# A change to a kernel

A Trainium2 kernel in raw Bass. Each change is traced through the code before it is run; then its result is given, and at the end why.

## The inputs

The reference program's inputs, by name, type and shape:

~~~text
x: float32 [4, 512, 512]
ctx_1024: float32 [4, 512, 256]
mask_BxS2_bf1: bool [4, 512]
L0_attn_Wq_w: float32 [512, 512]
L0_attn_Wq_b: float32 [512]
L0_attn_Wk_w: float32 [32, 512]
L0_attn_Wk_b: float32 [32]
L0_attn_Wv_w: float32 [32, 512]
L0_attn_Wv_b: float32 [32]
L0_xattn_Wq: float32 [128, 256]
L0_xattn_bq: float32 [128]
L0_xattn_Wk: float32 [128, 256]
L0_xattn_bk: float32 [128]
L0_ffn_gate_up_packed: int32 [2816, 64]
L0_ffn_gate_up_scales: float16 [4, 2816]
L0_ffn_down_packed: int32 [512, 176]
L0_ffn_down_scales: float16 [11, 512]
L1_attn_Wqkv_w: float32 [1536, 512]
L1_attn_Wqkv_b: float32 [1536]
L1_attn_out_w: float32 [512, 512]
L1_attn_out_b: float32 [512]
L1_xattn_Wq: float32 [512, 2048]
L1_xattn_Wk: float32 [256, 1024]
L1_xattn_Wv: float32 [256, 1024]
L1_xattn_Wo: float32 [2048, 512]
L1_ffn_Wr: float32 [32, 512]
L1_ffn_U: float32 [32, 512, 16]
L1_ffn_V: float32 [32, 16, 512]
L1_ffn_attr: float32 [32, 32]
L1_ffn_Wa: float32 [1, 32]
~~~

## The kernel

This version passes the check below. Parts that the changes do not touch are left out, as marked.

~~~python
from contextlib import ExitStack
import concourse.bass as bass
from concourse import mybir
P = 128
F32 = mybir.dt.float32
F32R = mybir.dt.float32r
BF16 = mybir.dt.bfloat16
F16 = mybir.dt.float16
I32 = mybir.dt.int32
U32 = mybir.dt.uint32
U8 = mybir.dt.uint8
ALU = mybir.AluOpType
ACT = mybir.ActivationFunctionType
AX = mybir.AxisListType
B, S, D = 4, 512, 512
QT = S // P
T = B * QT
KC = D // P
TOK = B * S
NH, HD = 16, 32
C = 256
CC = C // P
class State:
# ... lines 24 to 35 left out
    def sems(self, *names):
        return [self.sem(n) for n in names]
def tensors(nc, stack):
    def sb(name, shape, dt):
        return stack.enter_context(nc.sbuf_tensor(name, shape, dt))
    def ps(name, shape, dt=F32):
        return stack.enter_context(nc.psum_tensor(name, shape, dt))
    return sb, ps
def reached(eng, sem, count):
    if not (isinstance(count, int) and count <= 0):
        eng.wait_ge(sem, count)
def setup(st, x_in):
    nc = st.nc
    x_loaded, zeroed, made = st.sems("x_loaded", "ident_zeroed", "ident_made")
# ... lines 50 to 64 left out
class Preparation:
    def __init__(self, st, loads, jobs, fills):
        self.st, self.loads, self.jobs, self.fills, self.banks = st, loads, jobs, fills, []
        self.loaded, self.filled, self.turned, self.hi_done, self.lo_done = st.sems(
            "w_loaded", "w_filled", "w_turned", "w_hi", "w_lo")
# ... lines 70 to 77 left out
    def turn(self, pe, j):
        sources, hi, lo = self.jobs[j]
        bank = self.banks[j % len(self.banks)]
        if j == 0:
            pe.wait_ge(self.loaded, 16 * len(self.loads))
        if j >= len(self.banks):
            pe.wait_ge(self.lo_done, j - len(self.banks) + 1)
        at = 0
        for s in sources:
            rows, cols = s.shape
            last = pe.transpose(bank[0:cols, at:at + rows], s, self.st.ident[0:rows, 0:rows])
            at += rows
        last.then_inc(self.turned, 1)
# ... lines 91 to 99 left out
    def take_hi(self, act, j):
        v, hi, lo = self.view(j)
        if j == 0 and self.fills:
            act.wait_ge(self.filled, len(self.fills))
        act.wait_ge(self.turned, j + 1)
        act.activation(hi, v, ACT.Copy).then_inc(self.hi_done, 1)
    def take_lo(self, dve, j):
        v, hi, lo = self.view(j)
        if j == 0 and self.fills:
            dve.wait_ge(self.filled, len(self.fills))
        dve.wait_ge(self.hi_done, j + 1)
        dve.tensor_tensor(lo, v, hi.bitcast(F32), ALU.subtract).then_inc(self.lo_done, 1)
# ... lines 112 to 132 left out
def norm_to_features(st, name, loads=(), jobs=(), fills=()):
    nc = st.nc
    R = 4
    var_ready, std_ready, chain, xn_ready, turned, hi_done, bank_free = st.sems(
        "var_ready", "std_ready", "norm_chain", "xn_ready", "x_turned", "xT_hi_done", "x_bank_free")
    prep = Preparation(st, loads, jobs, fills)
    with ExitStack() as stack:
        sb, ps = tensors(nc, stack)
# ... lines 141 to 145 left out
        with nc.Block() as block:
# ... lines 147 to 155 left out
            def _(dve):
# ... lines 157 to 160 left out
                def normalise(t):
                    if t >= R:
                        dve.wait_ge(bank_free, t - R + 1)
                    dve.tensor_scalar(xn[t % R][:], st.x[:, t, :], mv[:, 3, t:t + 1], mv[:, 4, t:t + 1], ALU.mult,
                                      ALU.add).then_inc(xn_ready, 1)
# ... lines 166 to 194 left out
def project(st, name, wT_hi, wT_lo, bias, kinds, q_dram, k_dram, v, vh):
# ... lines 196 to 206 left out
    with ExitStack() as stack:
        sb, ps = tensors(nc, stack)
# ... lines 209 to 213 left out
        with nc.Block() as block:
            @block.tensor
            def _(pe):
                pe.sem_inc(v_turned, 2)
# ... lines 218 to 242 left out
            def _(act):
                act.sem_inc(vT_ready, 2)
# ... lines 245 to 257 left out
            def _(dve):
                dve.sem_inc(lo_done, NQK)
                dve.sem_inc(v_read, 1)
# ... lines 261 to 275 left out
            def _(sp):
                for s in range(2):
                    sp.sem_inc(stored[s], 32)
                with sp.Fori(0, B) as b:
                    for f in range(NQK):
# ... lines 281 to 283 left out
                        for part, tile in enumerate((hi, lo)):
                            sp.dma_start(dram[part, f0 * P:f0 * P + n, bass.ds(b * S, S)], tile[f % 2][0:n, :].bitcast(F32))\
                                .then_inc(stored[f % 2], 16)
                for s in range(2):
                    sp.wait_ge(stored[s], 32 * (B * in_slot[s] + 1))
def attend(st, name, q_dram, k_dram, v, per_head, out):
    nc = st.nc
# ... lines 291 to 326 stand in the diff
            with eng.Fori(1, N // R - 1) as j:
                for s in range(R):
# ... lines 329 to 334 stand in the diff
                def load(i, s):
                    b, h = i // NH, i % NH
                    cols, rows = bass.ds(b * S, S), bass.ds(h * HD, HD)
                    krows = rows if per_head else slice(0, HD)
                    sp.dma_start(qs[s][0:HD, :].bitcast(F32), q_dram[0, rows, cols]).then_inc(loaded[s], 16)
                    sp.dma_start(qs[s][HD:3 * HD, :].bitcast(F32), q_dram[:, rows, cols]).then_inc(loaded[s], 16)
                    sp.dma_start(ks[s][0:2 * HD, :].bitcast(F32), k_dram[:, krows, cols]).then_inc(loaded[s], 16)
                    sp.dma_start(ks[s][2 * HD:3 * HD, :].bitcast(F32), k_dram[0, krows, cols]).then_inc(loaded[s], 16)
                for s in range(R):
                    load(s, s)
                with sp.Fori(1, N // R) as j:
                    for s in range(R):
                        i = R * j + s
                        sp.wait_ge(scored, 2 * (i - R + 1))
                        load(i, s)
            @block.tensor
            def _(pe):
                def maxes(i, s, half):
                    if half == 0:
                        pe.wait_ge(loaded[s], 64 // R * (i - s) + 64)
                    pe.wait_ge(max_read, 2 * i + half + 1)
                    for q in range(2):
                        c = (2 * half + q) * P
# ... lines 358 to 368 stand in the diff
                    pe.wait_ge(exp_done, 2 * i + half + 1)
                    for kt in (2 * half, 2 * half + 1):
# ... lines 371 to 563 stand in the diff
    nc = st.nc
    kinds = ["q"] * KC + ["k", "v"]
    q_dram = nc.dram_tensor("l0_q", (2, D, TOK), F32).ap()
    k_dram = nc.dram_tensor("l0_k", (2, HD, TOK), F32).ap()
    with ExitStack() as outer:
        sb, _ = tensors(nc, outer)
# ... lines 570 to 575 stand in the diff
            with ExitStack() as loading:
                sb, _ = tensors(nc, loading)
                wq = sb("l0_wq", [P, KC, D], F32)
                wkv = sb("l0_wkv", [HD, 2, D], F32)
                loads = [(wq[:], Wq_w.rearrange("(f p) d -> p f d", p=P)),
                         (wkv[:, 0, :], Wk_w), (wkv[:, 1, :], Wv_w),
                         (bias[:, 0:KC], Wq_b.rearrange("(f p) -> p f", p=P)),
                         (bias[0:HD, KC:KC + 1], column(Wk_b)), (bias[0:HD, KC + 1:KC + 2], column(Wv_b))]
                jobs = [([wq[:, f, c * P:(c + 1) * P] for f in range(KC)],
                         wT_hi[:, c, 0:D], wT_lo[:, c, 0:D]) for c in range(KC)]
                jobs += [([wkv[:, n, c * P:(c + 1) * P]], wT_hi[:, c, D + n * P:D + n * P + HD],
                          wT_lo[:, c, D + n * P:D + n * P + HD]) for c in range(KC) for n in range(2)]
# ... lines 588 to 591 left out
def load_context(st, ctx_in, ctxT_hi, ctxT_lo, more_loads, more_jobs, name):
    with ExitStack() as stack:
        sb, _ = tensors(st.nc, stack)
# ... lines 595 to 598 left out
                for b in range(B) for c in range(CC)]
        norm_to_features(st, name, loads, jobs + more_jobs)
def feature_attention(st, ctx_in, Wq, bq, Wk, bk):
    nc = st.nc
# ... lines 603 to 608 stand in the diff
        wT_lo = sb("fa_wT_lo", [P, CC, 2 * P], F32R)
        bias = sb("fa_bias", [P, 2], F32)
        with ExitStack() as loading:
# ... lines 612 to 622 left out
        rden = sb("fa_rden", [P, QT], F32)
# ... lines 624 to 627 left out
        turn = [ps(f"fa_turn{n}", [P, 512]) for n in range(2)]
        worked, work_read, hi_done, scored, nmax_ready, exp_done, rden_done, prob_ready, turned, att_hi, turn_read = \
            st.sems("worked", "work_read", "hi_done", "scored", "nmax_ready", "exp_done", "rden_done", "prob_ready",
# ... lines 631 to 635 left out
        with nc.Block() as block:
            @block.tensor
            def _(pe):
# ... lines 639 to 649 left out
                def energies(b):
                    pe.wait_ge(work_read, qk_use(b, 1) + 1)
                    for q in range(QT):
# ... lines 653 to 655 left out
                        last.then_inc(scored, 1)
                def turn_attention(b):
                    pe.wait_ge(prob_ready, b + 1)
                    for k in range(QT):
# ... lines 660 to 664 left out
                        last.then_inc(turned, 1)
                def mix(b, t):
# ... lines 667 to 686 left out
            def _(act):
# ... lines 688 to 698 left out
                for b in range(B):
                    for k in range(QT):
                        act.wait_ge(turned, QT * b + k + 1)
                        act.activation(attT_hi[:, k, :], turn[k % 2][:], ACT.Copy).then_inc(att_hi, 1)
# ... lines 703 to 706 left out
            def _(dve):
                def take_qk(b):
                    for n in range(2):
                        dve.wait_ge(hi_done, 2 * b + n + 1)
                        dve.scalar_tensor_tensor(lo[n][:], work[n][:], bias[:, n:n + 1], hi[n][:].bitcast(F32),
                                                 ALU.add, ALU.subtract).then_inc(work_read, 1)
                def maxima(b):
                    if b:
                        dve.wait_ge(exp_done, QT * b)
                    for q in range(QT):
                        dve.wait_ge(scored, QT * b + q + 1)
                        dve.tensor_reduce(nmax[:, q:q + 1], energy[:, q, :], AX.X, ALU.max, negate=True)\
                            .then_inc(nmax_ready, 1)
                def normalise(b):
                    dve.wait_ge(exp_done, QT * b + QT)
                    if b:
                        dve.wait_ge(prob_ready, b)
                    dve.reciprocal(rden[:], den[:]).then_inc(rden_done, 1)
                    dve.wait_ge(rden_done, b + 1)
                    for q in range(QT):
                        last = dve.tensor_scalar(prob[:, q, :], prob[:, q, :], rden[:, q:q + 1], None, ALU.mult)
                    last.then_inc(prob_ready, 1)
# ... lines 729 to 735 left out
                for b in range(B):
                    for k in range(QT):
                        dve.wait_ge(att_hi, QT * b + k + 1)
                        dve.tensor_tensor(attT_lo[:, k, :], turn[k % 2][:], attT_hi[:, k, :].bitcast(F32),
                                          ALU.subtract).then_inc(turn_read, 1)
# ... lines 741 to 748 left out
def turn_scales(nc, st, scale, gate_up_scales, down_scales, weights):
    NC = scale.shape[2]
    with ExitStack() as stack:
        sb, ps = tensors(nc, stack)
# ... lines 753 to 758 left out
        s32_ready, s_turned = st.sems("s32_ready", "s_turned")
        with nc.Block() as block:
# ... lines 761 to 771 left out
            def _(dve):
# ... lines 773 to 777 left out
                for row, by in enumerate((4.0, -1.0)):
                    dve.tensor_scalar(scale[:, row, :, 0:2, :], gu, by, None, ALU.mult)
                    dve.tensor_scalar(scale[:, row, :, 2, :], dn, by, None, ALU.mult)
def packed_ffn(st, gate_up_packed, gate_up_scales, down_packed, down_scales):
    nc = st.nc
    I = gate_up_packed.shape[0] // 2
    NC = I // P
    WORDS = D // 8
# ... lines 786 to 791 stand in the diff
        csc = sb("ffn_csc", [P, 2, 3 * KC], F32)
        turn_scales(nc, st, scale, gate_up_scales, down_scales,
                    [(packed[:], gate_up_packed.rearrange("(f p) w -> p f w", p=P)),
# ... lines 795 to 808 left out
        turn = [ps(f"ffn_turn{s}", [P, 512]) for s in range(2)]
# ... lines 810 to 812 left out
        mag_in, mag_ready, sgn_ready, csc_ready, f_ready, scaled, w_ready, turned, w_hi, turn_read = st.sems(
            "mag_in", "mag_ready", "sgn_ready", "csc_ready", "f_ready", "scaled", "w_ready", "turned",
            "w_hi", "turn_read")
        gu_done, silu_done, h_ready, h_hi_done, h_lo_done, y_done, y_read, y_zero, sq_done, ms_ready, rms_ready = \
            st.sems("gu_done", "silu_done", "h_ready", "h_hi_done", "h_lo_done", "y_done", "y_read", "y_zero",
# ... lines 818 to 824 left out
        with nc.Block() as block:
# ... lines 826 to 829 left out
            def _(pe):
                def turn_weights(c, n):
# ... lines 832 to 836 left out
                    last.then_inc(turned, 1)
# ... lines 838 to 892 left out
            def _(act):
                act.sem_inc(silu_done, 2)
                def scale_weights(c):
                    act.wait_ge(csc_ready, c + 1)
                    act.wait_ge(f_ready, c + 1)
                    for n in range(3):
                        for k in range(KC):
                            col = n * KC + k
                            last = act.activation(w32[:, n, k * P:(k + 1) * P], w32[:, n, k * P:(k + 1) * P],
                                                  ACT.Identity, bias=csc[:, 1, col:col + 1],
                                                  scale=csc[:, 0, col:col + 1])
                    last.then_inc(scaled, 1)
                def take_hi(c, s, n):
                    act.wait_ge(turned, 3 * c + n + 1)
                    dst = dn_hi[s][:] if n == 2 else gu_hi[s][:, n, :, :].rearrange("p k f -> p (k f)")
                    act.activation(dst, turn[n % 2][:], ACT.Copy).then_inc(w_hi, 1)
# ... lines 909 to 946 left out
            def _(dve):
# ... lines 948 to 970 left out
                def values(c):
# ... lines 972 to 987 left out
                def take_lo(c, s, n):
                    dve.wait_ge(w_hi, 3 * c + n + 1)
                    hi, lo = (dn_hi[s][:], dn_lo[s][:]) if n == 2 else \
                        (x[s][:, n, :, :].rearrange("p k f -> p (k f)") for x in (gu_hi, gu_lo))
                    dve.tensor_tensor(lo, turn[n % 2][:], hi.bitcast(F32), ALU.subtract).then_inc(turn_read, 1)
                def hidden(c, b, part):
                    u = B * c + b
                    if part == 0:
                        dve.wait_ge(silu_done, u + 3)
                        dve.wait_ge(gu_done, 2 * u + 2)
                        dve.tensor_tensor(h32[b % 2][:], u_bank[b % 2][:], sl[b % 2][:], ALU.mult).then_inc(h_ready, 1)
# ... lines 999 to 1054 left out
                dve.tensor_scalar(ss[:, 1, :], ss[:, 0, :], 1.0 / D, 1e-6, ALU.mult, ALU.add).then_inc(ms_ready, 1)
                dve.wait_ge(rms_ready, 1)
                dve.reciprocal(ss[:, 3, :], ss[:, 2, :]).then_inc(ms_ready, 1)
                dve.wait_ge(ms_ready, 2)
# ... lines 1059 to 1061 left out
def turn_tile(eng_pe, bank, source, ident):
    for c in range(KC):
        last = eng_pe.transpose(bank[:, c * P:(c + 1) * P], source[:, c * P:(c + 1) * P], ident)
    return last
def layer1_attention(st, Wqkv_w, Wqkv_b, out_w, out_b):
    nc = st.nc
    kinds = ["q"] * KC + ["k"] * KC + ["v"] * KC
    q_dram = nc.dram_tensor("l1_q", (2, D, TOK), F32).ap()
    k_dram = nc.dram_tensor("l1_k", (2, D, TOK), F32).ap()
    with ExitStack() as outer:
        sb, _ = tensors(nc, outer)
        v = sb("l1_v", [P, T, NH, HD], F32)
        ow_hi = sb("l1_ow_hi", [P, KC, D], F32R)
        ow_lo = sb("l1_ow_lo", [P, KC, D], F32R)
# ... lines 1076 to 1081 stand in the diff
            raw = v[:].rearrange("p t h d -> p (t h d)").rearrange("p (f d) -> p f d", d=D)
            sources = [Wqkv_w[n * D:(n + 1) * D, :] for n in range(3)] + [out_w]
            loads = [(raw[:, n * KC:(n + 1) * KC, :], w.rearrange("(f p) d -> p f d", p=P))
                     for n, w in enumerate(sources)]
            loads.append((bias[:], Wqkv_b.rearrange("(f p) -> p f", p=P)))
            loads.append((out_bias[:], out_b.rearrange("(a d) -> a d", a=1).to_broadcast([P, D])))
            parts = [[w[:, :, n * D:(n + 1) * D] for w in (wT_hi, wT_lo)] for n in range(3)] + [(ow_hi, ow_lo)]
            jobs = [([raw[:, n * KC + f, c * P:(c + 1) * P] for f in range(KC)], hi[:, c, :], lo[:, c, :])
                    for n, (hi, lo) in enumerate(parts) for c in range(KC)]
            norm_to_features(st, "l1a", loads, jobs)
            project(st, "l1p", wT_hi, wT_lo, bias, kinds, q_dram, k_dram, v, P // HD)
# ... lines 1093 to 1095 left out
def sb_tensor(nc, stack, name, shape, dt=F32):
    return stack.enter_context(nc.sbuf_tensor(name, shape, dt))
def output_projection(st, ao, w_hi, w_lo, bias):
    nc = st.nc
    with ExitStack() as stack:
        sb, ps = tensors(nc, stack)
# ... lines 1102 to 1104 left out
        turn = [ps(f"op_turn{s}", [P, D]) for s in range(2)]
        bank = [ps(f"op_bank{s}", [P, D]) for s in range(2)]
        copied, turned, hi_done, lo_done, done, read, biased = st.sems(
            "op_copied", "op_turned", "op_hi", "op_lo", "op_done", "op_read", "op_biased")
        with nc.Block() as block:
# ... lines 1110 to 1115 left out
            def _(pe):
                def turn_a(t, s):
                    pe.wait_ge(copied, t + 1)
                    pe.wait_ge(lo_done, t + 1)
                    turn_tile(pe, turn[s], a32[s], st.ident[:]).then_inc(turned, 1)
# ... lines 1121 to 1139 left out
            def _(act):
                act.sem_inc(done, 2)
                with act.Fori(0, T // 2) as j:
                    for s in range(2):
                        t = 2 * j + s
                        act.wait_ge(turned, t + 1)
                        act.wait_ge(done, t + 1)
                        act.activation(a_hi[s][:], turn[s][:], ACT.Copy).then_inc(hi_done, 1)
            @block.vector
            def _(dve):
                dve.sem_inc(lo_done, 2)
                dve.sem_inc(read, 2)
# ... lines 1152 to 1155 left out
                def take_lo(t, s):
                    dve.wait_ge(hi_done, t + 1)
                    dve.tensor_tensor(a_lo[s][:], turn[s][:], a_hi[s][:].bitcast(F32), ALU.subtract)\
                        .then_inc(lo_done, 1)
# ... lines 1160 to 1167 left out
                with dve.Fori(0, T // 2 - 1) as j:
                    for s in range(2):
                        t = 2 * j + s
                        copy(t + 2, s)
                        take_lo(t + 1, 1 - s)
                        add(t, s)
                take_lo(T - 1, 1)
                add(T - 2, 0)
                add(T - 1, 1)
def routed_mixture(st, Wr, U, V, attr, Wa, out):
    nc = st.nc
    NS, R = Wr.shape[0], U.shape[2]
    F = NS * R
    FC = F // P
# ... lines 1182 to 1187 stand in the diff
        u_lo = sb("mix_u_lo", [P, KC, F], F32R)
        v32 = sb("mix_v32", [P, FC, D], F32)
        v_hi = sb("mix_v_hi", [P, FC, D], F32R)
        v_lo = sb("mix_v_lo", [P, FC, D], F32R)
# ... lines 1192 to 1213 left out
        first = sc
# ... lines 1215 to 1230 left out
        v_hi_done, made, scored, sc_read, sc_turned, sc_taken, chain, e_in, e_out, aw_in, aw_out, g_ready, g_turned, \
            gT_hi_done, gT_done = st.sems(
                "v_hi_done", "made", "scored", "sc_read", "sc_turned", "sc_taken", "mix_chain", "e_in", "e_out",
                "aw_in", "aw_out", "g_ready", "g_turned", "gT_hi_done", "gT_done")
        hu_done, hu_copied, spread_done, z_made, z_hi_done, z_lo_done, out_done, x_ready, stored = st.sems(
            "hu_done", "hu_copied", "spread_done", "z_made", "z_hi_done", "z_lo_done", "out_done", "x_ready",
            "stored")
        with nc.Block() as block:
            @block.gpsimd
            def _(pool):
                pool.iota(number[:, 0, :], pattern=[[1, NS]], base=0, channel_multiplier=0,
                          allow_small_or_imprecise_dtypes=True).then_inc(made, 1)
                pool.memset(spread[:], 1.0).then_inc(made, 1)
                pool.wait_ge(made, 2)
                pool.affine_select(out=spread[:], in_=spread[:], compare_op=ALU.is_ge, fill=0.0, base=0,
                                   pattern=[[1, F]], channel_multiplier=-R).then_inc(made, 1)
                pool.wait_ge(made, 3)
                pool.affine_select(out=spread[:], in_=spread[:], compare_op=ALU.is_ge, fill=0.0, base=R - 1,
                                   pattern=[[-1, F]], channel_multiplier=R).then_inc(made, 1)
                for w in (gT_hi, gT_lo):
                    pool.memset(w[:].bitcast(F32), 0.0).then_inc(made, 1)
            @block.tensor
            def _(pe):
# ... lines 1254 to 1288 left out
                def mix(b, s, q):
# ... lines 1290 to 1359 left out
            def _(dve):
# ... lines 1361 to 1369 left out
                for c in range(FC):
                    dve.wait_ge(v_hi_done, FC)
                    dve.tensor_tensor(v_lo[:, c, :], v32[:, c, :], v_hi[:, c, :].bitcast(F32), ALU.subtract)\
                        .then_inc(v_hi_done, 1)
# ... lines 1374 to 1385 left out
                dve.tensor_tensor(e[:], sc[:], top[:, :, 0:1].to_broadcast(full), ALU.subtract).then_inc(e_in, 1)
                link(dve.tensor_copy(idx_f[:], idx[:, :, 0:2]))
                dve.wait_ge(made, 6)
# ... lines 1389 to 1409 left out
                dve.tensor_tensor(g[:], g[:], over(den, 3, full), ALU.mult).then_inc(g_ready, 1)
# ... lines 1411 to 1415 left out
                def batch(b, s, first):
                    for c in range(FC):
# ... lines 1418 to 1420 left out
                        dve.tensor_tensor(z[c % 2], g_bank[c % 2][:], hu[c % 2], ALU.mult).then_inc(z_made, 1)
# ... lines 1422 to 1444 left out
def over(rows, n, shape):
    return rows[:, n, :].rearrange("p (t a) -> p t a", a=1).to_broadcast(shape)
def cross_attention(st, ctx_in, mask, Wq, Wk, Wv, Wo):
    nc = st.nc
    HX = 128
    G = Wk.shape[1] // HX
    NR = Wq.shape[1] // HX // G
    NU = G * B
    LOW = -1e30
# ... lines 1454 to 1459 stand in the diff
        mask8 = sb("xa_mask8", [P, B, S], U8)
        mask_bias = sb("xa_mask_bias", [P, S], F32)
        PIECE = KC // 2 * NR * HX
        assert PIECE == 2 * CC * HX == D
# ... lines 1464 to 1477 left out
        pT_hi = sb("xa_pT_hi", [P, QT - 1, S], F32R)
        pT_lo = sb("xa_pT_lo", [P, QT - 1, S], F32R)
# ... lines 1480 to 1485 left out
        o_bank = ps("xa_o_bank", [P, S])
        out_bank = ps("xa_out_bank", [P, D])
        mask_in, mask_ready, maximum_next, rounding_next, raw_in_0, raw_in_1, split, weighed_first = st.sems(
            "mask_in", "mask_ready", "maximum_next", "rounding_next", "raw_in_0", "raw_in_1", "split", "weighed_first")
        k_done, k_hi_done, k_lo_done, vT_done, vT_copied, v_done, v_hi_done, v_lo_done, q_done, q_hi_done, \
            q_lo_done = st.sems("k_done", "k_hi_done", "k_lo_done", "vT_done", "vT_copied", "v_done", "v_hi_done",
                                "v_lo_done", "q_done", "q_hi_done", "q_lo_done")
        scored, maxed, exp_done, clamped, inverted, turned, pT_hi_done, pT_lo_done, weighed, o_hi_done, o_lo_done, \
            out_done, added = st.sems("scored", "maxed", "exp_done", "clamped", "inverted", "turned", "pT_hi_done",
# ... lines 1495 to 1512 left out
        with nc.Block() as block:
            @block.sync
            def _(sp):
                def load(g):
                    for i, n in enumerate(STAGING):
# ... lines 1518 to 1529 left out
                        else:
                            sp.dma_start(raw[n][:], Wo[bass.ds((g * NR + i - 3) * HX, HX), :]).then_inc(raw_in[n], 16)
# ... lines 1532 to 1538 left out
            def _(pool):
                def rounded(eng, hi, raw):
                    eng.sem_inc(rounding_next, 1)
# ... lines 1542 to 1565 left out
            def _(pe):
# ... lines 1567 to 1618 left out
                def weigh(u, s, r, kt):
                    n = NR * u + r
                    pe.wait_ge(pT_lo_done, QT * n + kt + 1)
                    if kt == 0:
                        reached(pe, o_lo_done, n)
                        pe.wait_ge(v_lo_done, u + 1)
                    keys = slice(kt * HX, (kt + 1) * HX)
                    for m, (v, p_) in enumerate(((v_hi, pT_hi), (v_hi, pT_lo), (v_lo, pT_hi))):
                        last = pe.matmul(o_bank[:], v[s][:, keys], p_[:, kt % (QT - 1), :], start=(kt == 0 and m == 0),
                                         stop=(kt == QT - 1 and m == 2))
                    if kt == 0:
                        last.then_inc(weighed_first, 1)
                    if kt == QT - 1:
                        last.then_inc(weighed, 1)
# ... lines 1633 to 1780 left out
            def _(dve):
                def take_lo(hi_done, count, lo, bank, hi, lo_done):
                    dve.wait_ge(hi_done, count)
                    dve.tensor_tensor(lo, bank, hi.bitcast(F32), ALU.subtract).then_inc(lo_done, 1)
# ... lines 1785 to 1876 left out
        st = State(nc, ctx)
# ... lines 1878 to 1902 left out
~~~

## The check

Each version is built for the chip and then run in the instruction-level simulator with its race detector on. The run must end, and the outputs must be finite and agree with the reference within bounds. A version can fail by a data race, a semaphore race, a deadlock, NaN or inf, wrong values, a read of memory that it has not written, or a refusal by the build. The simulator fills memory that was never written with NaN and refuses most reads of bytes that still belong to an earlier tile. The race detector takes semaphore waits and drains, with what follows from them, as order. Queue order serves between TensorE's matmuls and transposes, except in the row-tile case below; on another engine it does not order a compute instruction's write after an earlier compute instruction's read, whatever the distance. It also counts as data races, when nothing orders them, two engines on one PSUM bank and 32-partition quadrant, reads included; two matmuls from different row tiles of one tiling mode into one bank and quadrant; and two Pool instructions in which different Q7 cores both read or both write the same 16 partitions, the cores being counted from each operand's start partition. A wait on an engine's compute instruction covers its earlier compute instructions. Most reads of SBUF or PSUM bytes last written under another tensor's name are refused, padding included.

## Change 1, to the kernel above

~~~diff
--- before.py
+++ after.py
@@ -291,36 +291,31 @@
     N = B * NH
     scale = HD ** -0.5
     STK = 3 * HD
-    maxed, max_read, mrow_in, mrow_turned, mrow_ready, scored, exp_done, weighed, o_read = st.sems(
-        "maxed", "max_read", "mrow_in", "mrow_turned", "mrow_ready", "scored", "exp_done", "weighed", "o_read")
-    turned, oT_ready = st.sems("turned", "oT_ready")
-    max_hi_done, rden_done, on_done, made, v_staged, v_hi_done, split_next, pT_hi_done, pT_lo_done, cleared, \
-        last_lo_done, ks_made, vs_cleared, vs_made = st.sems(
-        "max_hi_done", "rden_done", "on_done", "made", "v_staged", "v_hi_done", "split_next", "pT_hi_done",
-        "pT_lo_done", "cleared", "last_lo_done", "ks_made", "vs_cleared", "vs_made")
     R = 4
+    W = 2 * HD
+    maxed, max_read, ms_ready, mrow_turned, mrow_ready, scored, exp_done, weighed, oT_ready, turned, o_read = st.sems(
+        "maxed", "max_read", "ms_ready", "mrow_turned", "mrow_ready", "scored", "exp_done", "weighed", "oT_ready",
+        "turned", "o_read")
+    max_hi_done, rden_done, on_done, ks_made, vs_cleared, vs_made, v_staged, oT_cleared = st.sems(
+        "max_hi_done", "rden_done", "on_done", "ks_made", "vs_cleared", "vs_made", "v_staged", "oT_cleared")
     loaded = st.sems(*(f"qk_loaded_{s}" for s in range(R)))
     add = out is st.x
     with ExitStack() as stack:
         sb, ps = tensors(nc, stack)
-        qs, ks = ([st.xT_hi[:, row, s * S:(s + 1) * S] for s in range(R)] for row in (2, 3))
-        pT_hi, pT_lo = ([w[:, s, :].rearrange("p (k q) -> p k q", k=QT) for s in range(2)]
-                        for w in (st.xT_hi, st.xT_lo))
-        pT = [sb(f"{name}_pT{s}", [P, QT, S], F32) for s in range(2)]
+        qs, ks = ([sb(f"{name}_{side}{s}", [P, S], F32R) for s in range(R)] for side in "qk")
+        pT = [sb(f"{name}_pT{s}", [P, QT, S], F32) for s in range(R)]
         mx = sb(f"{name}_mx", [P, QT, 1], F32)
-        ms = sb(f"{name}_ms", [P, QT, P], F32R)
-        rden = sb(f"{name}_rden", [P, QT, 1], F32)
+        ms = [sb(f"{name}_ms{s}", [P, QT, 2], F32R) for s in range(2)]
+        rden = sb(f"{name}_rden", [P, QT, 2, 1], F32)
         warm = sb(f"{name}_warm", [P, 1], F32)
-        on = sb(f"{name}_on", [P, QT, HD], F32)
-        vs = [sb(f"{name}_vs{s}", [P, QT, P], F32R) for s in range(2)]
-        OUTS = 2 * HD + 1
-        fold = sb(f"{name}_fold", [OUTS, HD + 1], F32)
+        on = sb(f"{name}_on", [P, QT, 2, HD], F32)
+        vs = [sb(f"{name}_vs{s}", [P, QT, 2, W], F32) for s in range(2)]
+        oT = sb(f"{name}_oT", [P, S], F32)
         max_bank = ps(f"{name}_max_bank", [P, 2, S])
         score_bank = ps(f"{name}_score_bank", [P, QT, S])
-        o_bank = ps(f"{name}_o_bank", [P, 512])
+        o_bank = ps(f"{name}_o_bank", [P, S])
         m_bank = ps(f"{name}_m_bank", [P, QT, P])
-        oT = sb(f"{name}_oT", [OUTS, S], F32)
-        o4 = o_bank[:, 0:QT * (HD + 1)].rearrange("p (q d) -> p q d", q=QT)
+        o4 = o_bank[:].rearrange("p (q n d) -> p q n d", q=QT, n=2)
         def rounds(eng, body):
             for s in range(R):
                 body(s, s)
@@ -329,6 +324,10 @@
                     body(R * j + s, s)
             for s in range(R):
                 body(N - R + s, s)
+        def early(i, n):
+            return isinstance(i, int) and i < n
+        def late(i, n):
+            return isinstance(i, int) and i >= N - n
         with nc.Block() as block:
             @block.sync
             def _(sp):
@@ -358,11 +357,11 @@
                         last = pe.matmul(max_bank[:, q, :], qs[s][0:STK, c:c + P], ks[s][0:STK, :],
                                          start=True, stop=True)
                     last.then_inc(maxed, 1)
-                def max_rows(i):
-                    pe.wait_ge(mrow_in, i + 1)
+                def max_rows(i, s):
+                    pe.wait_ge(ms_ready, i + 1)
                     pe.wait_ge(mrow_ready, i + 1)
                     for q in range(QT):
-                        last = pe.matmul(m_bank[:, q, :], ms[:, q, :], st.ident_r[:], start=True, stop=True)
+                        last = pe.matmul(m_bank[0:2, q, :], ms[s % 2][:, q, :], st.ident_r[:], start=True, stop=True)
                     last.then_inc(mrow_turned, 1)
                 def scores(i, s, half):
                     pe.wait_ge(mrow_ready, i + 2)
@@ -371,193 +370,172 @@
                         last = pe.matmul(score_bank[:, kt, :], ks[s][0:STK + 2, kt * P:(kt + 1) * P],
                                          qs[s][0:STK + 2, :], start=True, stop=True)
                     last.then_inc(scored, 1)
-                def weigh(i, s, half):
-                    if half == 0:
-                        pe.wait_ge(v_staged, i + 1)
-                        pe.wait_ge(o_read, i + 1)
-                    pe.wait_ge(pT_lo_done, 2 * i + half + 5)
-                    if half:
-                        pe.wait_ge(last_lo_done, i + 3)
-                    for kt in (2 * half, 2 * half + 1):
-                        for m, part in enumerate((pT_hi, pT_lo)):
-                            last = pe.matmul(o_bank[:], vs[s % 2][:, kt, :], part[s % 2][:, kt, :],
-                                             start=(kt == 0 and m == 0), stop=(kt == QT - 1 and m == 1))
-                    if half:
+                def weigh(i, s, kt):
+                    if kt == 0:
+                        pe.wait_ge(v_staged, i // 2 + 1)
+                        pe.wait_ge(o_read, i // 2 + 1)
+                        pe.wait_ge(exp_done, 2 * i + 6)
+                    for n in range(2):
+                        last = pe.matmul(o_bank[W * n:W * n + W, :], vs[s // 2][:, kt, n, :], pT[s + n][:, kt, :],
+                                         start=(kt == 0), stop=(kt == QT - 1))
+                    if kt == QT - 1:
                         last.then_inc(weighed, 1)
                 def turn(i):
-                    pe.wait_ge(oT_ready, i + 1)
+                    pe.wait_ge(oT_ready, i // 2 + 1)
                     for q in range(QT):
-                        last = pe.matmul(o4[:, q, :], oT[:, q * P:(q + 1) * P], fold[:],
-                                         start=True, stop=True)
+                        last = pe.transpose(o_bank[:, q * P:(q + 1) * P], oT[:, q * P:(q + 1) * P], st.ident[:])
                     last.then_inc(turned, 1)
                 def step(i, s):
-                    first, final = isinstance(i, int) and i == 0, isinstance(i, int) and i == N - 1
+                    ahead = not late(i, 2)
                     scores(i, s, 0)
                     scores(i, s, 1)
-                    if not final:
-                        maxes(i + 1, (s + 1) % R, 1)
-                    if not first:
-                        weigh(i - 1, s - 1, 0)
-                        weigh(i - 1, s - 1, 1)
-                    if not (isinstance(i, int) and i >= N - 2):
-                        maxes(i + 2, (s + 2) % R, 0)
-                    if not final:
-                        max_rows(i + 1)
-                    if not first:
-                        turn(i - 1)
+                    if s % 2 == 0:
+                        if not early(i, 4):
+                            turn(i - 4)
+                        if ahead:
+                            maxes(i + 2, (s + 2) % R, 0)
+                        if not late(i, 1):
+                            max_rows(i + 1, (s + 1) % R)
+                        if not early(i, 2):
+                            weigh(i - 2, (s - 2) % R, 0)
+                            weigh(i - 2, (s - 2) % R, 1)
+                        if ahead:
+                            maxes(i + 2, (s + 2) % R, 1)
+                    else:
+                        if ahead:
+                            maxes(i + 2, (s + 2) % R, 0)
+                        if not early(i, 2):
+                            weigh(i - 3, (s - 3) % R, 2)
+                        if not late(i, 1):
+                            max_rows(i + 1, (s + 1) % R)
+                        if not early(i, 2):
+                            weigh(i - 3, (s - 3) % R, 3)
+                        if ahead:
+                            maxes(i + 2, (s + 2) % R, 1)
                 pe.sem_inc(mrow_turned, 1)
-                pe.sem_inc(weighed, 2)
-                maxes(0, 0, 0)
-                maxes(0, 0, 1)
-                pe.wait_ge(made, 1)
+                for i in range(2):
+                    maxes(i, i, 0)
+                    maxes(i, i, 1)
                 pe.wait_ge(ks_made, 1)
-                max_rows(0)
-                maxes(1, 1, 0)
+                max_rows(0, 0)
                 rounds(pe, step)
-                weigh(N - 1, 1, 0)
-                weigh(N - 1, 1, 1)
-                turn(N - 1)
+                turn(N - 4)
+                for kt in range(QT):
+                    weigh(N - 2, R - 2, kt)
+                turn(N - 2)
             @block.gpsimd
             def _(pool):
-                pool.sem_inc(last_lo_done, 2)
+                pool.memset(oT[:], 0.0).then_inc(oT_cleared, 1)
+                pool.wait_ge(oT_cleared, 1)
                 for s in range(R):
                     last = pool.memset(ks[s][STK:STK + 2, :].bitcast(F32), 1.0)
                 last.then_inc(ks_made, 1)
                 pool.wait_ge(ks_made, 1)
                 for w in vs:
-                    last = pool.memset(w[:].bitcast(F32), 0.0)
+                    last = pool.memset(w[:], 0.0)
                 last.then_inc(vs_cleared, 1)
                 pool.wait_ge(vs_cleared, 1)
                 for w in vs:
-                    last = pool.memset(w[:, :, 2 * HD:OUTS].bitcast(F32), 1.0)
+                    last = pool.memset(w[:, :, :, HD:HD + 1], 1.0)
                 last.then_inc(vs_made, 1)
                 pool.wait_ge(vs_made, 1)
-                with pool.Fori(0, N // 2) as j:
+                pool.sem_inc(weighed, 2)
+                with pool.Fori(0, N // 4) as j:
                     for s in range(2):
-                        i = 2 * j + s
-                        pool.wait_ge(weighed, i + 1)
-                        values = v[:, bass.ds(i // NH * QT, QT), i % NH if per_head else 0, :]
-                        pool.tensor_copy(vs[s][:, :, 0:HD], values).then_inc(v_hi_done, 1)
-                        pool.wait_ge(v_hi_done, i + 1)
-                        pool.sem_inc(split_next, 1)
-                        pool.tensor_tensor(vs[s][:, :, HD:2 * HD], values, vs[s][:, :, 0:HD].bitcast(F32),
-                                           ALU.subtract).then_inc(v_staged, 1)
-                        pool.wait_ge(pT_hi_done, 2 * i + 2)
-                        pool.tensor_tensor(pT_lo[s][:, QT - 1, :], pT[s][:, QT - 1, :],
-                                           pT_hi[s][:, QT - 1, :].bitcast(F32), ALU.subtract)\
-                            .then_inc(last_lo_done, 1)
+                        p = 2 * j + s
+                        b, h = p // (NH // 2), p % (NH // 2) * 2
+                        pool.wait_ge(weighed, p + 1)
+                        for n in range(2):
+                            values = v[:, bass.ds(b * QT, QT), bass.ds(h + n, 1) if per_head else slice(0, 1), :]
+                            last = pool.tensor_copy(vs[s][:, :, n:n + 1, 0:HD], values)
+                        last.then_inc(v_staged, 1)
             @block.scalar
             def _(act):
                 act.sem_inc(exp_done, 2)
                 act.sem_inc(mrow_ready, 1)
                 def rows(i, s):
                     act.wait_ge(mrow_turned, i + 2)
-                    act.activation(qs[s][STK:STK + 2, :], m_bank[STK:STK + 2, :, :].rearrange("p q c -> p (q c)"),
+                    act.activation(qs[s][STK:STK + 2, :], m_bank[0:2, :, :].rearrange("p q c -> p (q c)"),
                                    ACT.Copy).then_inc(mrow_ready, 1)
                 def take_oT(i):
-                    act.wait_ge(weighed, i + 3)
-                    act.activation(oT[:], o_bank[0:OUTS, :], ACT.Copy).then_inc(oT_ready, 1)
+                    act.wait_ge(weighed, i // 2 + 3)
+                    act.activation(oT[:], o_bank[:], ACT.Copy).then_inc(oT_ready, 1)
                 def step(i, s):
-                    def take_hi(half):
-                        tiles = slice(2 * half, 2 * half + 2)
-                        act.wait_ge(exp_done, 2 * i + half + 3)
-                        act.wait_ge(weighed, i + 1)
-                        act.activation(pT_hi[s % 2][:, tiles, :], pT[s % 2][:, tiles, :], ACT.Copy)\
-                            .then_inc(pT_hi_done, 1)
+                    if s % 2 == 0 and not early(i, 4):
+                        take_oT(i - 4)
                     for half in range(2):
                         tiles = slice(2 * half, 2 * half + 2)
                         act.wait_ge(scored, 2 * i + half + 1)
-                        act.wait_ge(pT_lo_done, 2 * i + half + 1)
-                        if half:
-                            act.wait_ge(last_lo_done, i + 1)
-                        act.activation(pT[s % 2][:, tiles, :], score_bank[:, tiles, :], ACT.Exp, scale=scale)\
+                        act.wait_ge(weighed, i // 2 + 1)
+                        act.activation(pT[s][:, tiles, :], score_bank[:, tiles, :], ACT.Exp, scale=scale)\
                             .then_inc(exp_done, 1)
-                    take_hi(0)
-                    if not isinstance(i, int) or i >= 1:
-                        take_oT(i - 1)
-                    if not isinstance(i, int) or i < N - 1:
+                    if not late(i, 1):
                         rows(i + 1, (s + 1) % R)
-                    take_hi(1)
                 act.activation(warm[:], st.ident[:, 0:1], ACT.Exp)
+                act.wait_ge(oT_cleared, 1)
                 rows(0, 0)
                 rounds(act, step)
-                take_oT(N - 1)
+                take_oT(N - 4)
+                take_oT(N - 2)
             @block.vector
             def _(dve):
                 def reduce(i, half):
                     if half == 0:
-                        reached(dve, mrow_in, i)
+                        reached(dve, ms_ready, i)
                     dve.wait_ge(maxed, 2 * i + half + 1)
                     dve.tensor_reduce(mx[:, 2 * half:2 * half + 2, 0], max_bank[:], AX.X, ALU.max)\
                         .then_inc(max_read, 1)
-                def split_max(i):
+                def split_max(i, s):
                     dve.wait_ge(max_read, 2 * i + 3)
-                    dve.wait_ge(mrow_turned, i + 1)
-                    dve.tensor_scalar(ms[:, :, STK:STK + 1], mx[:], -1.0, None, ALU.mult).then_inc(max_hi_done, 1)
+                    reached(dve, mrow_turned, i)
+                    dve.tensor_scalar(ms[s % 2][:, :, 0:1], mx[:], -1.0, None, ALU.mult).then_inc(max_hi_done, 1)
                     dve.wait_ge(max_hi_done, i + 1)
-                    dve.scalar_tensor_tensor(ms[:, :, STK + 1:STK + 2], mx[:], -1.0,
-                                             ms[:, :, STK:STK + 1].bitcast(F32), ALU.mult, ALU.subtract)\
-                        .then_inc(mrow_in, 1)
-                def invert(i):
-                    dve.wait_ge(turned, i + 1)
-                    dve.reciprocal(rden[:], o4[:, :, HD:HD + 1]).then_inc(rden_done, 1)
+                    dve.scalar_tensor_tensor(ms[s % 2][:, :, 1:2], mx[:], -1.0, ms[s % 2][:, :, 0:1].bitcast(F32),
+                                             ALU.mult, ALU.subtract).then_inc(ms_ready, 1)
                 def dest(i):
-                    return out[:, bass.ds(i // NH * QT, QT), bass.ds(i % NH * HD, HD)]
+                    return out[:, bass.ds(i // NH * QT, QT), bass.ds(i % NH * HD, 2 * HD)]\
+                        .rearrange("p q (n d) -> p q n d", n=2)
                 def normalise(i):
-                    dve.wait_ge(rden_done, i + 1)
-                    dve.tensor_tensor(on[:] if add else dest(i), o4[:, :, 0:HD], rden[:].to_broadcast([P, QT, HD]),
-                                      ALU.mult).then_inc(o_read, 1)
+                    pair = i // 2
+                    dve.wait_ge(turned, pair + 1)
+                    dve.reciprocal(rden[:], o4[:, :, :, HD:HD + 1]).then_inc(rden_done, 1)
+                    dve.wait_ge(rden_done, pair + 1)
+                    if add:
+                        reached(dve, on_done, pair)
+                    dve.tensor_tensor(on[:] if add else dest(i), o4[:, :, :, 0:HD],
+                                      rden[:].to_broadcast([P, QT, 2, HD]), ALU.mult).then_inc(o_read, 1)
                 def add_out(i):
                     if add:
-                        dve.wait_ge(o_read, i + 2)
+                        dve.wait_ge(o_read, i // 2 + 2)
                         dve.tensor_tensor(dest(i), dest(i), on[:], ALU.add).then_inc(on_done, 1)
-                def take_lo(i, s, half):
-                    tiles = slice(2, 3) if half else slice(0, 2)
-                    dve.wait_ge(pT_hi_done, 2 * i + half + 1)
-                    dve.tensor_tensor(pT_lo[s % 2][:, tiles, :], pT[s % 2][:, tiles, :],
-                                      pT_hi[s % 2][:, tiles, :].bitcast(F32), ALU.subtract).then_inc(pT_lo_done, 1)
                 def step(i, s):
-                    first, final = isinstance(i, int) and i == 0, isinstance(i, int) and i == N - 1
-                    earlier = not (isinstance(i, int) and i < 2)
-                    if not final:
-                        reduce(i + 1, 0)
-                    if earlier:
-                        invert(i - 2)
-                        normalise(i - 2)
-                    if not first:
-                        take_lo(i - 1, s - 1, 1)
-                    if earlier:
-                        add_out(i - 2)
-                    if not final:
-                        reduce(i + 1, 1)
-                        split_max(i + 1)
-                    take_lo(i, s, 0)
-                dve.sem_inc(pT_lo_done, 4)
+                    if s % 2 == 0 and not early(i, 4):
+                        normalise(i - 4)
+                    if not late(i, 2):
+                        reduce(i + 2, 0)
+                    if s % 2 == 0 and not early(i, 4):
+                        add_out(i - 4)
+                    if not late(i, 2):
+                        reduce(i + 2, 1)
+                        split_max(i + 2, s)
                 dve.sem_inc(max_read, 1)
                 dve.sem_inc(o_read, 1)
-                dve.memset(ms[:].bitcast(F32), 0.0)
-                dve.memset(fold[:], 0.0).then_inc(cleared, 1)
-                dve.wait_ge(cleared, 1)
-                dve.tensor_copy(fold[0:HD, 0:HD], st.ident[0:HD, 0:HD])
-                dve.tensor_copy(fold[HD:2 * HD, 0:HD], st.ident[HD:2 * HD, HD:2 * HD])
-                dve.tensor_copy(fold[2 * HD:OUTS, HD:HD + 1], st.ident[2 * HD:OUTS, 2 * HD:OUTS]).then_inc(made, 1)
-                reduce(0, 0)
-                reduce(0, 1)
-                split_max(0)
+                for i in range(2):
+                    reduce(i, 0)
+                    reduce(i, 1)
+                    split_max(i, i)
                 rounds(dve, step)
-                for i in (N - 2, N - 1):
-                    invert(i)
+                for i in (N - 4, N - 2):
                     normalise(i)
                     add_out(i)
-                    if i == N - 2:
-                        take_lo(N - 1, 1, 1)
 def persistent(st):
     sb, _ = tensors(st.nc, st.ctx)
     st.x = sb("x_res", [P, T, D], F32)
     st.ident = sb("ident", [P, P], F32)
     st.ident_r = sb("ident_r", [P, P], F32R)
-    st.xT_hi = sb("xT_hi", [P, KC, TOK], F32R)
-    st.xT_lo = sb("xT_lo", [P, KC, TOK], F32R)
+def features(st, stack, name):
+    st.xT_hi = sb_tensor(st.nc, stack, f"{name}_xT_hi", [P, KC, TOK], F32R)
+    st.xT_lo = sb_tensor(st.nc, stack, f"{name}_xT_lo", [P, KC, TOK], F32R)
 def column(v):
     return v.rearrange("(p a) -> p a", a=1)
 def layer0_attention(st, Wq_w, Wq_b, Wk_w, Wk_b, Wv_w, Wv_b):
@@ -570,6 +548,7 @@
         v = sb("l0_v", [P, T, 1, HD], F32)
         with ExitStack() as stack:
             sb, _ = tensors(nc, stack)
+            features(st, stack, "l0")
             wT_hi = sb("l0_wT_hi", [P, KC, len(kinds) * P], F32R)
             wT_lo = sb("l0_wT_lo", [P, KC, len(kinds) * P], F32R)
             bias = sb("l0_bias", [P, len(kinds)], F32)
@@ -603,6 +582,7 @@
     assert S == D
     with ExitStack() as stack:
         sb, ps = tensors(nc, stack)
+        features(st, stack, "fa")
         ctxT_hi = sb("fa_ctxT_hi", [P, CC, TOK], F32R)
         ctxT_lo = sb("fa_ctxT_lo", [P, CC, TOK], F32R)
         wT_hi = sb("fa_wT_hi", [P, CC, 2 * P], F32R)
@@ -786,6 +766,7 @@
     MAG, SIGN, BASE = 7 << 22, 1 << 31, 124 << 23
     with ExitStack() as stack:
         sb, ps = tensors(nc, stack)
+        features(st, stack, "ffn")
         packed = sb("ffn_packed", [P, 2 * NC, WORDS], I32)
         dpacked = sb("ffn_dpacked", [P, KC, I // 8], I32)
         scale = sb("ffn_scale", [P, 2, NC, 3, KC], F32)
@@ -1076,6 +1057,7 @@
         out_bias = sb("l1_out_bias", [P, D], F32)
         with ExitStack() as stack:
             sb, _ = tensors(nc, stack)
+            features(st, stack, "l1")
             wT_hi = sb("l1_wT_hi", [P, KC, 3 * D], F32R)
             wT_lo = sb("l1_wT_lo", [P, KC, 3 * D], F32R)
             bias = sb("l1_bias", [P, 3 * KC], F32)
@@ -1182,6 +1164,7 @@
     AD = attr.shape[1]
     with ExitStack() as stack:
         sb, ps = tensors(nc, stack)
+        features(st, stack, "mix")
         wr_hi = sb("mix_wr_hi", [P, KC, P], F32R)
         wr_lo = sb("mix_wr_lo", [P, KC, P], F32R)
         u_hi = sb("mix_u_hi", [P, KC, F], F32R)
@@ -1454,6 +1437,7 @@
     scale = HX ** -0.5
     with ExitStack() as stack:
         sb, ps = tensors(nc, stack)
+        features(st, stack, "xa")
         ctxT_hi = sb("xa_ctxT_hi", [P, CC, TOK], F32R)
         ctxT_lo = sb("xa_ctxT_lo", [P, CC, TOK], F32R)
         load_context(st, ctx_in, ctxT_hi, ctxT_lo, [], [], "xa_prep")
~~~

### Trace

1. Hunks in order.
- `attend` head: new semaphores `ms_ready`, `oT_cleared`; `qs`, `ks` become own tensors; `pT` gets 4 slots, `ms` 2 slots of [P,4,2], `vs` F32 [P,4,2,64], `oT` [P,512]; `o4` spans `o_bank`.
- `early`, `late` helpers.
- `max_rows` writes `m_bank[0:2]` from `ms[s % 2]`.
- PE: `weigh` per head pair, `turn` by transposes, new `step`. Pool: stages `vs`, seeds `weighed`. ACT: `pT_hi` copies removed, `rows` reads `m_bank[0:2]`. DVE: `take_lo`, `fold` removed, work per pair. `xT_hi/lo` leave `persistent`.
- Six hunks call `features` inside the stacks of l0, fa, ffn, l1, mix, xa.

2. Counts, with N = 64 and pair p = i // 2. Seeds: `weighed` 2, `exp_done` 2, `mrow_ready` 1, `mrow_turned` 1, `max_read` 1, `o_read` 1. After pair p `weighed` is p+3 and `o_read` is p+2. After exp(i, half) `exp_done` is 2i+half+3. After `max_rows(k)` `mrow_turned` is k+2.

3. Slots. Step 2 runs `weigh(0, 0, 0..1)` and step 3 runs `weigh(0, 0, 2..3)`. Step 4 uses slot (0-2)%4 = 2 and step 5 uses (1-3)%4 = 2, both for i = 2, so `pT[2], pT[3], vs[1]`. Pool puts pair 1 in `vs[1]`, heads 2 and 3. Step 30 (s = 2) weighs i = 28 in slot 0 with `vs[0]`; p = 14 is even, b = 1, h = 12, and 28 % 16 = 12. Step 63 finishes i = 60; the tail weighs 62 in slot 2. Producer and consumer slots agree.

4. `pT`. Can `weigh` read too early? `exp_done >= 2i+6` is exp(i+1, 1), the last of the four writes, and it covers the earlier ones. Can Exp overwrite a slot in use? For i = 4 or 5, `weighed >= 3` means pair 0 is finished, the reader of slots 0 and 1. For i = 63, 32 means pair 29 (i = 58, 59), slots 2 and 3. Both directions are held.

5. `vs`. The zero memset, the ones column at index 32 and the copies are separated by `vs_cleared` and `vs_made`. A refill waits `weighed >= p+1`, pair p-2; `weigh` waits `v_staged >= p+1`. Do different Q7 cores meet on partitions 96 onward? The `ks[s][96:98]` memsets sit between `wait_ge(oT_cleared, 1)` and `wait_ge(ks_made, 1)`, which fence them from the full-width memsets.

6. The seed of `weighed` moved to Pool while PE still increments it. Could PE's increment meet ACT's wait for 1? PE's first increment follows `wait_ge(v_staged, 1)`. That count comes from a copy issued after Pool's own `wait_ge(weighed, 1)`, which only the seed can meet at that point. The seed precedes every PE increment.

7. `o_bank` has four users in turn.
- `weigh(p)` waits `o_read >= p+1`, the multiply of pair p-1.
- `take_oT` waits `weighed >= p+3`.
- `turn` waits `oT_ready >= p+1`.
- `normalise` waits `turned >= p+1`.
No two engines hold the bank together. `oT` is rewritten after `weighed`, which covers the earlier `turn(p-1)`; the Pool memset is covered by ACT's `oT_cleared` wait. Two accumulation groups are open at once, on partitions 0:64 and 64:128, both with `start=(kt == 0)`. The Trainium skill, "PSUM — Partial Sum Buffer", states that a first matmul clears bits only on the quadrants it writes and that groups in different quadrants are independent. Both use rows 0:128, one row tile. The interleaved `maxes` and `max_rows` write other banks, so the sums survive. Banks total 2+4+1+1 = 8.

8. Layout. Partition 64n+d of `o_bank` holds value d for d < 32, the denominator at d = 32, zeros above. The transpose puts it in column 128q+64n+d, which is `o4[:, q, n, d]`. `dest(i)` covers 64 columns from i % 16 · 32 with i even, at most 448+64 = 512. The indices match.

9. `mx`, `ms`, `m_bank`. `reduce(i, 0)` waits `ms_ready >= i`, the last read of `mx` by `split_max(i-1)`. `split_max(i)` waits `mrow_turned >= i`, which is `max_rows(i-2)`, the reader of the same parity slot. Both columns of `ms` are written, so the removed memset is not missed. `max_rows(i)` waits `mrow_ready >= i+1`, `rows(i-1)`. `rows` writes `qs[s][96:98]` after `mrow_turned >= i+2`, which covers `scores(i-4)`. Rows 0:96 of `qs`, `ks` come by DMA under the new names, and `scores` reads 0:98 only, all written.

10. DVE neighbours. The reciprocal rewrites `rden` after the previous multiply read it: `turned` follows `oT_ready`, `weighed` and PE's `o_read >= p+1` wait, a chain that reaches that multiply. `on` is rewritten after `on_done >= pair`; `add_out` waits `o_read >= p+2`. The multiply has one PSUM input.

11. Progress. Prologue: `maxes` needs `max_read` 1, 2, 3, 4; DVE supplies them, `split_max(0)` skips its wait and `split_max(1)` is met by the seed. Step 4 on PE:
- `turn(0)` needs `take_oT(0)`, first in ACT step 4, which needs `weighed` 3 from PE step 3.
- `maxes(6, 0)` needs `max_read` 13, `reduce(5, 1)` of DVE step 3, and load 6 needs `scored` 6.
- `max_rows(5)` needs `ms_ready` 6, DVE step 3.
- `weigh(2)` needs `o_read` 2 from `normalise(0)`, which needs the `turn(0)` already issued.
- `maxes(6, 1)` needs `reduce(6, 0)`, next on DVE.
In the tail, step 62 handles pair 29 on all three engines, then pairs 30 and 31 alternate turn, normalise, weigh, take, turn. Every wait points backwards.

12. `features`. `attend` no longer names `xT`, drops 64 KiB and adds about 32 KiB (`qs`, `ks` 16, `pT` 16 more). Other phases allocate the same 64 KiB later. The printed calls to `norm_to_features` in l1, and through `load_context` in xa, come after `features`. The writes of `xT`, the calls in l0, fa, ffn and mix, and the buffers of `output_projection` are left out.

13. Operand legality. Three forms are new. The F32 `weigh` output starts at partition 64; the Trainium skill, "TensorE: Matmul & The Clock Gate", allows column positions 0/32/64/96 taken from the output's start. The F32R matmul of `max_rows` has two columns and starts at partition 0; the ACT copy reads partitions 0:2 and writes 96:98, both quadrant starts. The Trainium skill does not say whether a two-column float32r weight or this shifted copy is refused, so these stay open.

14. Weighing. No printed line yields a race, a cycle, an unwritten read or a wrong index. The riskiest access is the four-way reuse of `o_bank`, closed by `pe.wait_ge(o_read, i // 2 + 1)` and the chain of step 7. The remaining risk is a build refusal of the forms in step 13, then a use of `xT` in omitted lines. The version is expected to pass.

Verdict before the run: it passes the check (chance of passing: 62 in 100).

### Result

The version passed the check. It also gave the right result on a Trainium2 chip.

## Why change 1 passed

A near version failed with a data race:

~~~text
RaceCondition: Serialization hazard (Pool instruction with Q7 core 6 writing SBUF partitions 96-111 then Pool instruction with Q7 core 0 writing SBUF partitions 96-111): the earlier instruction is Pool instruction #11 and engine Pool is only synchronized with Pool instructions through #10 when the current instruction issues; two Q7 cores both reading, or both writing, the same 16 SBUF partitions at the same time can corrupt data and hang the Pool engine (seen on trn2 hardware). Make the Pool engine wait for the earlier instruction's completion before it issues the current one.
Earlier instruction:
[cut]
~~~

From that version to this one:

~~~diff
--- before.py
+++ after.py
@@ -427,7 +427,9 @@
             def _(pool):
                 pool.memset(oT[:], 0.0).then_inc(oT_cleared, 1)
+                pool.wait_ge(oT_cleared, 1)
                 for s in range(R):
                     last = pool.memset(ks[s][STK:STK + 2, :].bitcast(F32), 1.0)
                 last.then_inc(ks_made, 1)
+                pool.wait_ge(ks_made, 1)
                 for w in vs:
                     last = pool.memset(w[:], 0.0)
~~~

The tightest place is the Pool prologue, where the change puts the full-width `pool.memset(oT[:], 0.0)` in front of the memsets of `ks[s][STK:STK + 2, :]`, partitions 96:98. `pool.wait_ge(oT_cleared, 1)` holds those memsets until the first completes.

The near version lacked that wait and also `pool.wait_ge(ks_made, 1)`, which comes after the `ks` memsets and so cannot hold them back. Its message names core 6, then core 0, both writing partitions 96-111, with Pool synchronized only through #10. Instruction #11 is likely the `oT` memset and the later one the first `ks` memset; the names are cut. The rule comes from the message and the check: cores count from each operand's start partition, and two cores writing one 16-partition group need a wait, even across different tensors.

The Trainium skill, "GPSIMD Engine Reference", agrees that consecutive Pool instructions are no barrier between cores. On trn2 this has been seen to corrupt data and hang the engine, as the message says; the near version was not run on a chip.

`pool.wait_ge(ks_made, 1)` fences the reverse pair, `ks` then `vs`; the kernel before the change already had it and had no Pool memset ahead of `ks` in that block. Its removal alone is not run.

`o_bank` is held by the chain `o_read`, `weighed`, `oT_ready`, `turned`. The chip run also gave the right result.

The trace in hindsight. Step 5 decided it: it asked whether different Q7 cores meet from partition 96 onward and named both waits. Step 14 ranked the reuse of `o_bank` as riskiest, while the near version broke at the place of step 5. Step 12 rested on left-out lines: the writes of `xT` and the calls in l0, fa, ffn and mix. The build and the chip run settle the two open doubts of step 13: the two-column F32R matmul and the copy from partitions 0:2 to 96:98 were accepted and gave right values, as was the output at partition 64, which step 13 had already taken as allowed. The pass also settles the omitted uses of `xT`.

To carry over. When a change adds a Pool instruction next to one whose operand starts at a different partition and both write the same 16-partition group, check that a wait or an explicit drain on Pool covers the earlier one's completion, on both sides and even when the tensors differ.
